# A change to a kernel

A Trainium2 kernel in Tile for eight cores. Each change is traced through the code before it is run; then its result is given, and at the end why.

## The inputs

From the reference program:

~~~python
kernel_name = 'mk_prb_d2_jaxref_r8_ee9512'
~~~

The reference program's inputs, by name, type and shape, before any split over the cores:

~~~text
L0_attn_x: bfloat16 [8, 512, 128]
L0_attn_kernel: bfloat16 [3, 16, 128, 64]
L0_attn_WO: bfloat16 [1, 1024, 128]
L0_ffn_W_r: bfloat16 [128, 128]
L0_ffn_W_k: bfloat16 [128, 128]
L0_ffn_W_v: bfloat16 [128, 128]
L0_ffn_mu_r: bfloat16 [128]
L0_ffn_mu_k: bfloat16 [128]
L1_attn_Wq: bfloat16 [256, 128]
L1_attn_Wk: bfloat16 [256, 128]
L1_attn_Wv: bfloat16 [128, 128]
L1_attn_Wo: bfloat16 [128, 128]
L1_attn_gamma: bfloat16 [16]
L1_attn_beta: bfloat16 [16]
L1_ffn_router_w: bfloat16 [8, 128]
L1_ffn_w1: bfloat16 [8, 128, 512]
L1_ffn_b1: bfloat16 [8, 512]
L1_ffn_w2: bfloat16 [8, 512, 128]
L1_ffn_b2: bfloat16 [8, 128]
~~~

## The kernel

This version passes the check below. Parts that the changes do not touch are left out, as marked.

~~~python
import concourse.bass as bass
import concourse.tile as tile
from concourse import mybir
from concourse.masks import make_identity
F32 = mybir.dt.float32
BF = mybir.dt.bfloat16
I32 = mybir.dt.int32
ALU = mybir.AluOpType
ACT = mybir.ActivationFunctionType
AX = mybir.AxisListType
ET = mybir.EngineType
S = 512
C = 128
H0 = 16
D0 = 64
E = 8
HID = 512
CAP = 129
ROUNDS = 7
# ... lines 20 to 23 left out
def kernel(tc, ins, outs):
    nc = tc.nc
    out = outs[0]
    x_in = ins["L0_attn_x"]
    V, A, T, G = nc.vector, nc.scalar, nc.tensor, nc.gpsimd
    with (
# ... lines 30 to 41 stand in the diff
            return ap.rearrange("p a b -> p (a b)")
        x_sb = cp.tile([128, 4, C], BF, name="x_sb")
        ker = ins["L0_attn_kernel"]
        wq = cp.tile([128, H0, D0], BF, name="wq")
        wk = cp.tile([128, H0, D0], BF, name="wk")
        wv = cp.tile([128, H0, D0], BF, name="wv")
# ... lines 48 to 51 left out
        nc.sync.dma_start(out=wk[:, 0:HG], in_=kv[1][:, 0:HG])
        nc.scalar.dma_start(out=wq[:, HG:], in_=kv[0][:, HG:])
        nc.sync.dma_start(out=wk[:, HG:], in_=kv[1][:, HG:])
        nc.sync.dma_start(out=wv[:, 0:8], in_=kv[2][:, 0:8])
        nc.sync.dma_start(out=wv[:, 8:16], in_=kv[2][:, 8:16])
        wsm = cp.tile([128, 3, C], BF, name="wsm")
# ... lines 58 to 67 stand in the diff
            nc.sync.dma_start(out=wo0[64 * hh:64 * hh + 64, :, :], in_=wo_v[hh])
        w1qk = cp.tile([128, 4, C], BF, name="w1qk")
        nc.sync.dma_start(out=w1qk[:, 0:2, :], in_=ins["L1_attn_Wq"].rearrange("(i p) c -> p i c", p=128))
        nc.sync.dma_start(out=w1qk[:, 2:4, :], in_=ins["L1_attn_Wk"].rearrange("(i p) c -> p i c", p=128))
        w1vo = cp.tile([128, 2, C], BF, name="w1vo")
        nc.sync.dma_start(out=w1vo[:, 0, :], in_=ins["L1_attn_Wv"][:, :])
        nc.sync.dma_start(out=w1vo[:, 1, :], in_=ins["L1_attn_Wo"][:, :])
        rw = cp.tile([E, C], BF, name="rw")
        nc.sync.dma_start(out=rw[:], in_=ins["L1_ffn_router_w"][:, :])
        w1 = cp.tile([128, E, HID], BF, name="w1")
        w1b = cp.tile([128, E, HID], BF, name="w1b")
        w1_v = ins["L1_ffn_w1"].rearrange("e d h -> d e h")
        nc.sync.dma_start(out=w1[:], in_=w1_v)
        nc.sync.dma_start(out=w1b[:], in_=w1_v[127:128].to_broadcast([128, E, HID]))
        w2 = cp.tile([128, E, 4, C], BF, name="w2")
        nc.sync.dma_start(out=w2[:], in_=ins["L1_ffn_w2"].rearrange("e (k p) d -> p e k d", p=128))
        b2p = cp.tile([128, C], BF, name="b2p")
        ms = tc.manual_schedule(engines={ET.PE, ET.Activation, ET.DVE, ET.Pool})
        ms.__enter__()
        ident = cp.tile([128, 128], BF, name="ident")
        make_identity(nc, ident[:])
        nhalf = cp.tile([128, 4], F32, name="nhalf")
        G.memset(nhalf[:], -0.5)
        onesf = cp.tile([128, 128], F32, name="onesf")
# ... lines 92 to 97 stand in the diff
        def sumsq(grp):
            hs = slice(0, HG) if grp == 0 else slice(HG, H0)
            n = (HG if grp == 0 else H0 - HG) * D0
            for i, w in enumerate([wq, wk]):
                junk = wp.tile([128, 1024], BF, name="junk", tag="junk")
                A.activation(out=junk[:, 0:n], in_=flat(w[:, hs]), func=ACT.Square, accum_out=ssq[:, grp, i:i + 1])
        def guard(grp):
            p = mm()
# ... lines 106 to 108 left out
        def both():
            V.tensor_tensor(out=safe[:, 2:3], in0=safe[:, 0:1], in1=safe[:, 1:2], op=ALU.mult)
        sumsq(0)
        def ln_stats(src, n):
            st = wp.tile([128, 4, 6], F32, name="st")
            mv = wp.tile([128, 4, 2], F32, name="mv")
# ... lines 115 to 118 left out
            ve = wp.tile([128, 4], F32, name="ve")
            V.tensor_scalar(out=ve[:, 0:n], in0=mv[:, 0:n, 1], scalar1=1e-5, scalar2=None, op0=ALU.add)
            rs = wp.tile([128, 4], F32, name="rs")
            G.tensor_tensor(out=rs[:, 0:n], in0=ve[:, 0:n], in1=nhalf[:, 0:n], op=ALU.pow)
            return mv, rs
        def ln_apply(src, n, mv, rs, xn):
            for t in range(n):
                V.tensor_scalar(out=xn[:, t, :], in0=src[t], scalar1=mv[:, t, 0:1], scalar2=rs[:, t:t + 1], op0=ALU.subtract, op1=ALU.mult)
        wqs = cp.tile([128, H0, D0], BF, name="wqs")
# ... lines 128 to 135 stand in the diff
        ln_apply(src0, 4, mv0, rs0, xn)
        sumsq(1)
        tp = mmb()
        for t in range(4):
            T.transpose(tp[:, 128 * t:128 * t + 128], xn[:, t, :], ident[:])
        V.tensor_copy(out=xnT[:, 2:2 + S], in_=tp[:])
        xcur = xnT[:, 2:2 + S]
        SC = 1.0 / (D0 * D0 * H0)
        v_sb = cp.tile([128, 4, H0, D0 + 1], BF, name="v_sb")
        G.memset(v_sb[:, :, :, D0:D0 + 1], 1.0)
# ... lines 146 to 169 stand in the diff
            scs[u] = []
            for c in range(2):
                sc = big()
                for w in range(2):
                    kt = 2 * c + w
                    for hh in range(2):
                        lo = 64 * hh
                        T.matmul(sc[:, hh, 256 * w:256 * w + 256], lhsT=kT[lo:lo + 64, j, 128 * kt:128 * kt + 128], rhs=qT[lo:lo + 64, j, 256 * half:256 * half + 256], start=True, stop=True)
                scs[u].append(sc)
        def expo(u):
            eT = wp.tile([128, 2, 2, 512], BF, name="eT", tag="eT", bufs=3)
            for c in range(2):
# ... lines 182 to 221 stand in the diff
        def fold_o():
            G.tensor_scalar(out=flat(wos[:]), in0=flat(wo0[:]), scalar1=safe[:, 2:3], scalar2=None, op0=ALU.mult)
        def pool_consts():
# ... lines 225 to 234 stand in the diff
            G.memset(v1[:, :, :, 8:9], 1.0)
            G.memset(b2p[:], 0.0)
            for e in range(E):
                nc.gpsimd.dma_start(out=b2p[16 * e:16 * e + 1, :], in_=ins["L1_ffn_b2"][e:e + 1, :])
# ... lines 239 to 254 stand in the diff
        om = cp.tile([128, 2], F32, name="om")
        mur, muk, gam, bet = (cols[:, i:i + 1] for i in range(4))
        def columns():
            for i in range(2):
                V.tensor_copy(out=grow[:, i], in_=rows[:, 2 * C + 16 * i:2 * C + 16 * i + 16].unsqueeze(1).to_broadcast([1, 8, 16]))
            p = mm()
            for i, r in enumerate([rows[:, 0:C], rows[:, C:2 * C], flat(grow[:, 0]), flat(grow[:, 1])]):
                T.matmul(p[:, i:i + 1], lhsT=r, rhs=ones1[:], start=True, stop=True)
            V.tensor_copy(out=cols[:], in_=p[:, 0:4])
            for o in range(2):
                V.tensor_scalar(out=gb[:, o, :], in0=cols[:, 2:4], scalar1=par[:, o:o + 1], scalar2=None, op0=ALU.mult)
            V.tensor_scalar(out=om[:], in0=cols[:, 0:2], scalar1=-1.0, scalar2=1.0, op0=ALU.mult, op1=ALU.add)
        wrT = cp.tile([128, 2, C], BF, name="wrT")
        wkT = cp.tile([128, 2, C], BF, name="wkT")
        wvT = cp.tile([128, C], BF, name="wvT")
        def ffn_weights():
            t_ = mmb()
            for i in range(3):
                T.transpose(t_[:, 128 * i:128 * i + 128], wsm[:, i, :], ident[:])
            for i, (mu, w) in enumerate([(mur, wrT), (muk, wkT)]):
                V.tensor_scalar(out=w[:, 0, :], in0=t_[:, 128 * i:128 * i + 128], scalar1=mu, scalar2=None, op0=ALU.mult)
                V.tensor_scalar(out=w[:, 1, :], in0=t_[:, 128 * i:128 * i + 128], scalar1=om[:, i:i + 1], scalar2=None, op0=ALU.mult)
            V.tensor_scalar(out=wvT[:], in0=t_[:, 256:384], scalar1=0.5, scalar2=None, op0=ALU.mult)
        th = cp.tile([128, 512], F32, name="th")
        kr = cp.tile([128, 512], BF, name="kr")
# ... lines 280 to 290 stand in the diff
            T.matmul(kp[:], lhsT=wkT[:, 1, :], rhs=xnT[:, 1:1 + S], start=False, stop=True)
            V.tensor_scalar(out=kr[:], in0=kp[:], scalar1=0.0, scalar2=None, op0=ALU.max)
            G.tensor_tensor(out=ka[:], in0=kr[:], in1=kr[:], op=ALU.mult)
        def ffn_v():
            vp = mm()
            for t in range(4):
                T.matmul(vp[:, 128 * t:128 * t + 128], lhsT=ka[:, 128 * t:128 * t + 128], rhs=wvT[:], start=True, stop=True)
            V.scalar_tensor_tensor(out=resid[:], in0=th[:], scalar=1.0, in1=vp[:], op0=ALU.add, op1=ALU.mult)
        w1qkT = cp.tile([128, 4 * C], BF, name="w1qkT")
        wvo = cp.tile([128, 264], BF, name="wvo")
        def l1_weights_a():
            p = mm()
            for i in range(4):
                T.matmul(p[:, 128 * i:128 * i + 128], lhsT=w1qk[:, i, :], rhs=cent[:], start=True, stop=True)
            V.tensor_copy(out=w1qkT[:], in_=p[:])
        def l1_weights_b():
            t_ = mmb()
            for i in range(2):
                T.transpose(t_[:, 128 * i:128 * i + 128], w1vo[:, i, :], ident[:])
            T.transpose(t_[:, 256:264], rw[:], ident[0:8, 0:8])
            V.tensor_copy(out=wvo[:], in_=t_[:, 0:264])
        flag = cp.tile([1, 1], I32, name="flag")
        def set_flag():
            V.tensor_scalar(out=flag[:], in0=safe[0:1, 2:3], scalar1=-1.0, scalar2=1.0, op0=ALU.mult, op1=ALU.add)
        def fallback(fv):
# ... lines 316 to 319 left out
            with tc.If(fv == 1, preferred_fallthrough_block=False):
                with tc.For_i(0, 8 * 128, 128) as woff, tc.For_i(0, S, 128) as toff:
# ... lines 322 to 337 left out
                    for hh in range(2):
# ... lines 339 to 352 left out
                        for kt in range(4):
                            T.matmul(a_[:, 0:65], lhsT=pT[:, 128 * kt:128 * kt + 128], rhs=vs[:, kt, 65 * hh:65 * hh + 65], start=(kt == 0), stop=(kt == 3))
                        rec = wp.tile([128, 1], F32, name="recs", bufs=1)
                        V.reciprocal(out=rec[:], in_=a_[:, 64:65])
                        V.tensor_scalar(out=aps_[:, lo_:lo_ + 64], in0=a_[:, 0:64], scalar1=rec[:], scalar2=None, op0=ALU.mult)
                    tp_ = mmb()
                    T.transpose(tp_[:, 0:128], aps_[:], ident[:])
                    aT = wp.tile([128, 128], BF, name="aT", bufs=1)
                    V.tensor_copy(out=aT[:], in_=tp_[:, 0:128])
                    p = mm()
                    T.matmul(p[:, 0:128], lhsT=aT[:], rhs=ws[:, 2, :], start=True, stop=True)
                    V.tensor_tensor(out=xrf[:, bass.ds(toff, 128)], in0=xrf[:, bass.ds(toff, 128)], in1=p[:, 0:128], op=ALU.add)
        x1 = cp.tile([128, 4, C], F32, name="x1")
        x2T = cp.tile([128, S], BF, name="x2T")
        x2o = cp.tile([128, S], BF, name="x2o")
        xn2 = cp.tile([128, 4, C], BF, name="xn2")
        pr = cp.tile([128, S], F32, name="pr")
        qn = cp.tile([128, 2, 2, S], BF, name="qn")
        kn = cp.tile([128, 2, S], BF, name="kn")
        yat = cp.tile([128, 4, 128], BF, name="yat")
        yT = cp.tile([128, S], BF, name="yT")
        hT = cp.tile([128, E, 4, S], BF, name="hT")
        lnst = {}
        def cs(h):
# ... lines 377 to 389 stand in the diff
        def l1_x2T(h):
            t_ = mmb()
            for t in range(2):
# ... lines 393 to 426 stand in the diff
            for t in range(2):
                T.matmul(p[:, t, :], lhsT=x2T[:, 256 * h + 128 * t:256 * h + 128 * t + 128], rhs=w1qkT[:], start=True, stop=True)
            sq = wp.tile([128, 2, 512], BF, name="sq", tag="sq")
            A.activation(out=sq[:], in_=p[:], func=ACT.Square, scale=0.25)
            qks[h] = (p, sq)
        def qk_stats(h):
            p, sq = qks[h]
            va = wp.tile([128, 64], F32, name="va")
            V.tensor_reduce(out=va[:], in_=sq[:].rearrange("p t (g f) -> p (t g) f", f=16), axis=AX.X, op=ALU.add)
            V.tensor_scalar(out=va[:], in0=va[:], scalar1=1e-5, scalar2=None, op0=ALU.add)
            yy = wp.tile([128, 64], F32, name="yy")
# ... lines 438 to 444 stand in the diff
                G.tensor_tensor(out=yy[:], in0=yy[:], in1=t1[:], op=ALU.mult)
            qks[h] = (p, yy)
        def qk_norm(h):
            p, yy = qks[h]
# ... lines 449 to 468 stand in the diff
                T.matmul(p[:, 128 * t:128 * t + 128], lhsT=x2T[:, 256 * h + 128 * t:256 * h + 128 * t + 128], rhs=wvo[:, 0:128], start=True, stop=True)
            V.tensor_copy(out=v1[:, 2 * h:2 * h + 2, :, 0:8], in_=p[:, 0:256].rearrange("p (t n d) -> p t n d", t=2, n=16))
        def expert(e, h):
            p = big()
            pv = p[:].rearrange("p a (b c) -> p (a b) c", b=2)
            for k in range(4):
                T.matmul(pv[:, k, :], lhsT=w1[:, e, 128 * k:128 * k + 128], rhs=x2o[:, cs(h)], start=True, stop=True)
            A.activation(out=hT[:, e, :, cs(h)], in_=pv, func=ACT.Gelu)
        sqs = {}
        def sqtile(h, hf, gp, kind):
            t0 = 2 * h
            if kind == "d":
                n, blocks = 256, [(0, t0, t0, 1), (128, t0 + 1, t0 + 1, 1)]
            elif kind == "l":
                n, blocks = 128, [(0, t0, t0 + 1, 1)]
            else:
                n, blocks = 256, [(0, kind, t0, 2)]
            p = big()
            for o in range(2):
                for col, st, q0, nq in blocks:
                    for w in range(2):
                        r0 = 32 * (2 * gp + w)
                        T.matmul(p[:, w, o * n + col:o * n + col + 128 * nq], lhsT=kn[r0:r0 + 32, hf, 128 * st:128 * st + 128], rhs=qn[r0:r0 + 32, hf, o, 128 * q0:128 * (q0 + nq)], start=True, stop=True)
            s_ = wp.tile([128, 2, 2, n], BF, name="s%s" % kind, tag="s%s" % kind)
            A.activation(out=s_[:].rearrange("p a b c -> p a (b c)"), in_=p[:, :, 0:2 * n], func=ACT.Square, scale=0.25)
            if kind == "d":
                sv = s_[:].rearrange("p a b (t c) -> p (a b t) c", c=128)
                G.affine_select(out=sv, in_=sv, pattern=[[0, 8], [1, 128]], compare_op=ALU.is_ge, fill=0.0, base=0, channel_multiplier=-1)
            sqs[h, hf, gp, kind] = s_
        def sqav(h, hf, gp, a):
            t0 = 2 * h
            d, l_ = sqs[h, hf, gp, "d"], sqs[h, hf, gp, "l"]
            for w in range(2):
                for o in range(2):
                    hd = 8 * hf + 2 * (2 * gp + w) + o
                    for t in range(2):
                        for st in range(t0 + t + 1):
                            if st < t0:
                                l = sqs[h, hf, gp, st][:, w, o, 128 * t:128 * t + 128]
                            elif st == t0 + t:
                                l = d[:, w, o, 128 * t:128 * t + 128]
                            else:
# ... lines 511 to 517 stand in the diff
            V.reciprocal(out=den[:], in_=den[:])
            V.tensor_tensor(out=yat[:, 2 * h:2 * h + 2].rearrange("p t (n d) -> p t n d", d=8), in0=a[:, :, :, 0:8], in1=den[:].unsqueeze(3).to_broadcast([128, 2, 16, 8]), op=ALU.mult)
            t_ = mmb()
            for t in range(2):
                T.transpose(t_[:, 128 * t:128 * t + 128], yat[:, 2 * h + t], ident[:])
            V.tensor_copy(out=yT[:, cs(h)], in_=t_[:, 0:256])
        lo = cp.tile([128, 1], F32, name="lo")
        thr = cp.tile([128, 1], F32, name="thr")
        cmpj = cp.tile([128, S], BF, name="cmpj")
        def search(r):
            if r == 0:
                V.memset(lo[:], 0.0)
                V.tensor_copy(out=thr[:], in_=jst[:, 0:1])
            cnt = wp.tile([128, 1], F32, name="cnt")
            V.tensor_scalar(out=cmpj[:], in0=pr[:], scalar1=thr[:], scalar2=0.0, op0=ALU.is_ge, op1=ALU.add, accum_out=cnt[:])
            ind = wp.tile([128, 1], BF, name="ind")
            V.tensor_scalar(out=ind[:], in0=cnt[:], scalar1=float(CAP) - 0.5, scalar2=None, op0=ALU.is_ge)
            n = mm()
            T.matmul(n[:, 0:1], lhsT=bdf, rhs=ind[:], start=True, stop=True)
            V.scalar_tensor_tensor(out=lo[:], in0=n[:, 0:1], scalar=float(17.0 ** -(r + 1)), in1=lo[:], op0=ALU.mult, op1=ALU.add)
            if r + 1 < ROUNDS:
                V.tensor_tensor(out=thr[:], in0=lo[:], in1=jst[:, r + 1:r + 2], op=ALU.add)
        gT = cp.tile([128, S], BF, name="gT")
        gt = cp.tile([128, 4, E], F32, name="gt")
        def gates():
            V.scalar_tensor_tensor(out=gT[:], in0=pr[:], scalar=lo[:], in1=pr[:], op0=ALU.is_ge, op1=ALU.mult)
            t_ = mmb()
            for t in range(4):
                T.transpose(t_[:, 128 * t:128 * t + 128], gT[:, 128 * t:128 * t + 128], ident[:])
            V.tensor_copy(out=gt[:], in_=t_[:].rearrange("p (t e j) -> p t e j", t=4, e=8)[:, :, :, 0])
        mine = cp.tile([128, 4, C], BF, name="mine")
        def attn_add(h):
            p = mm()
            for t in range(2):
                c0 = 256 * h + 128 * t
                T.matmul(p[:, 128 * t:128 * t + 128], lhsT=yT[:, c0:c0 + 128], rhs=wvo[:, 128:256], start=True, stop=False)
                T.matmul(p[:, 128 * t:128 * t + 128], lhsT=gT[:, c0:c0 + 128], rhs=b2p[:], start=False, stop=True)
            x1h = flat(x1[:, 2 * h:2 * h + 2])
            V.tensor_tensor(out=x1h, in0=p[:, 0:256], in1=x1h, op=ALU.add)
        def ypair(h, e0):
            p = big()
            for w in range(2):
                for t in range(2):
                    c0 = 256 * h + 128 * t
                    for k in range(4):
                        T.matmul(p[:, w, 128 * t:128 * t + 128], lhsT=hT[:, e0 + w, k, c0:c0 + 128], rhs=w2[:, e0 + w, k, :], start=(k == 0), stop=(k == 3))
            for w in range(2):
# ... lines 565 to 586 stand in the diff
            return lambda: projq(j)
# ... lines 588 to 696 stand in the diff
~~~

## The check

Each version is built for the chip and then run in the instruction-level simulator with its race detector on. The run must end, and the outputs must be finite and agree with the reference within bounds. A version can fail by a data race, a semaphore race, a deadlock, NaN or inf, wrong values, a read of memory that it has not written, or a refusal by the build. The simulator fills memory that was never written with NaN and refuses most reads of bytes that still belong to an earlier tile. Tile gives a tile its slot at its first write; tiles of one tag take their slots in the order in which the code first writes them, while other ready work may be reordered; a deadlock over slots is found when the kernel is built. The race detector takes semaphore waits and drains, with what follows from them, as order. Queue order serves between TensorE's matmuls and transposes, except in the row-tile case below; on another engine it does not order a compute instruction's write after an earlier compute instruction's read, whatever the distance. It also counts as data races, when nothing orders them, two engines on one PSUM bank and 32-partition quadrant, reads included; two matmuls from different row tiles of one tiling mode into one bank and quadrant; and two Pool instructions in which different Q7 cores both read or both write the same 16 partitions, the cores being counted from each operand's start partition. A wait on an engine's compute instruction covers its earlier compute instructions. Most reads of SBUF or PSUM bytes last written under another tensor's name are refused, padding included.

## Change 1, to the kernel above

~~~diff
--- before.py
+++ after.py
@@ -30,12 +30,12 @@
         tc.sbuf_pool(name="const", bufs=1) as cp,
         tc.sbuf_pool(name="work", bufs=2) as wp,
         tc.psum_pool(name="psA", bufs=3) as psA,
-        tc.psum_pool(name="psM", bufs=2) as psM,
+        tc.psum_pool(name="psM", bufs=1) as psM,
     ):
-        def mm():
-            return psM.tile([128, 512], F32, name="mm", tag="mm")
-        def mmb():
-            return psM.tile([128, 512], BF, name="mmb", tag="mm")
+        def mm(tag="y"):
+            return psM.tile([128, 512], F32, name="mm", tag=tag)
+        def mmb(tag="y"):
+            return psM.tile([128, 512], BF, name="mmb", tag=tag)
         def big():
             return psA.tile([128, 2, 512], F32, name="sc", tag="sc")
         def flat(ap):
@@ -58,10 +58,10 @@
         for i, n in enumerate(["L0_ffn_W_r", "L0_ffn_W_k", "L0_ffn_W_v"]):
             nc.sync.dma_start(out=wsm[:, i, :], in_=ins[n][:, :])
         rows = cp.tile([1, 2 * C + 32], BF, name="rows")
-        nc.sync.dma_start(out=rows[:, 0:C], in_=ins["L0_ffn_mu_r"][None, :])
-        nc.sync.dma_start(out=rows[:, C:2 * C], in_=ins["L0_ffn_mu_k"][None, :])
-        nc.sync.dma_start(out=rows[:, 2 * C:2 * C + 16], in_=ins["L1_attn_gamma"][None, :])
-        nc.sync.dma_start(out=rows[:, 2 * C + 16:2 * C + 32], in_=ins["L1_attn_beta"][None, :])
+        nc.gpsimd.dma_start(out=rows[:, 0:C], in_=ins["L0_ffn_mu_r"][None, :])
+        nc.gpsimd.dma_start(out=rows[:, C:2 * C], in_=ins["L0_ffn_mu_k"][None, :])
+        nc.gpsimd.dma_start(out=rows[:, 2 * C:2 * C + 16], in_=ins["L1_attn_gamma"][None, :])
+        nc.gpsimd.dma_start(out=rows[:, 2 * C + 16:2 * C + 32], in_=ins["L1_attn_beta"][None, :])
         wo0 = cp.tile([128, 8, C], BF, name="wo0")
         wo_v = ins["L0_attn_WO"][0].rearrange("(d j hh) m -> hh d j m", j=8, hh=2)
         for hh in range(2):
@@ -92,6 +92,21 @@
         G.memset(onesf[:], 1.0)
         xnT = cp.tile([128, S + 2], BF, name="xnT")
         G.memset(xnT[:, 0:2], 0.0)
+        ones1 = cp.tile([1, 1], BF, name="ones1")
+        identf = cp.tile([128, 128], F32, name="identf")
+        bd = cp.tile([128, 8, 16], BF, name="bd")
+        bdf = flat(bd[:])
+        cent = cp.tile([128, 128], BF, name="cent")
+        par = cp.tile([128, 2], F32, name="par")
+        wide = cp.tile([128, 8], F32, name="wide")
+        jst = cp.tile([128, ROUNDS], F32, name="jst")
+        jv = cp.tile([128, 1], F32, name="jv")
+        ii = cp.tile([128, 1], I32, name="ii")
+        m127 = cp.tile([128, 2], F32, name="m127")
+        G.memset(bd[:], 1.0)
+        G.affine_select(out=bd[:], in_=bd[:], pattern=[[-16, 8], [0, 16]], compare_op=ALU.is_ge, fill=0.0, base=0, channel_multiplier=1)
+        G.affine_select(out=bd[:], in_=bd[:], pattern=[[16, 8], [0, 16]], compare_op=ALU.is_ge, fill=0.0, base=15, channel_multiplier=-1)
+        G.iota(ii[:], pattern=[[0, 1]], base=0, channel_multiplier=1)
         ssq = cp.tile([128, 2, 2], F32, name="ssq")
         safe = cp.tile([128, 3], F32, name="safe")
         lim = -1.0 if FORCE_SAFE else 2.0 * GUARD * 65536.0 / 128.0
@@ -128,8 +143,19 @@
         def fold_q(grp, eng):
             hs = slice(0, HG) if grp == 0 else slice(HG, H0)
             eng.tensor_scalar(out=flat(wqs[:, hs]), in0=flat(wq[:, hs]), scalar1=safe[:, grp:grp + 1], scalar2=None, op0=ALU.mult)
+        def dve_consts():
+            V.scalar_tensor_tensor(out=cent[:], in0=bdf, scalar=-1.0 / 16, in1=ident[:], op0=ALU.mult, op1=ALU.add)
+            V.tensor_copy(out=wide[:], in_=bd[:, :, 0])
+            for o in range(2):
+                V.tensor_reduce(out=par[:, o:o + 1], in_=wide[:, o:8:2], axis=AX.X, op=ALU.add)
+            V.tensor_scalar(out=ii[:], in0=ii[:], scalar1=15, scalar2=None, op0=ALU.bitwise_and)
+            V.tensor_copy(out=jv[:], in_=ii[:])
+            V.tensor_scalar(out=jv[:], in0=jv[:], scalar1=1.0, scalar2=None, op0=ALU.add)
+            for r in range(ROUNDS):
+                V.tensor_scalar(out=jst[:, r:r + 1], in0=jv[:], scalar1=float(17.0 ** -(r + 1)), scalar2=None, op0=ALU.mult)
         src0 = [x_sb[:, t, :] for t in range(4)]
         mv0, rs0 = ln_stats(src0, 4)
+        dve_consts()
         guard(0)
         fold_q(0, V)
         xn = cp.tile([128, 4, C], BF, name="xn0")
@@ -146,24 +172,28 @@
         qT = cp.tile([128, 8, S], BF, name="qT")
         kT = cp.tile([128, 8, S], BF, name="kT")
         attnT = cp.tile([128, 8, S], BF, name="attnT")
+        pend = []
         def projq(j):
             p = mm()
             T.matmul(p[:], lhsT=flat(wqs[:, 2 * j:2 * j + 2, :]), rhs=xcur, start=True, stop=True)
-            V.tensor_copy(out=qT[:, j, :], in_=p[:])
+            pend.append(lambda: V.tensor_copy(out=qT[:, j, :], in_=p[:]))
         def projk(j):
             p = mm()
             T.matmul(p[:], lhsT=flat(wk[:, 2 * j:2 * j + 2, :]), rhs=xcur, start=True, stop=True)
-            (A.copy if j == 0 else V.tensor_copy)(out=kT[:, j, :], in_=p[:])
+            pend.append(lambda: (A.copy if j == 0 else V.tensor_copy)(out=kT[:, j, :], in_=p[:]))
+        def projv(kt):
+            p = mm()
+            T.matmul(p[:], lhsT=xnT[:, 2 + 128 * kt:2 + 128 * kt + 128], rhs=flat(wv[:, 8:16, :]), start=True, stop=True)
+            pend.append(lambda: V.tensor_copy(out=v_sb[:, kt, 8:16, 0:D0], in_=p[:].rearrange("p (a b) -> p a b", a=8)))
+        def copies():
+            while pend:
+                pend.pop(0)()
         def projv2(kt0, copy):
             p = big()
             for w in range(2):
                 T.matmul(p[:, w], lhsT=xnT[:, 2 + 128 * (kt0 + w):130 + 128 * (kt0 + w)], rhs=flat(wv[:, 0:8, :]), start=True, stop=True)
             copy(out=v_sb[:, kt0:kt0 + 2, 0:8, 0:D0], in_=p[:].rearrange("p t (a b) -> p t a b", a=8))
-        def projv(half, kt):
-            p = mm()
-            T.matmul(p[:], lhsT=xnT[:, 2 + 128 * kt:2 + 128 * kt + 128], rhs=flat(wv[:, 8 * half:8 * half + 8, :]), start=True, stop=True)
-            V.tensor_copy(out=v_sb[:, kt, 8 * half:8 * half + 8, 0:D0], in_=p[:].rearrange("p (a b) -> p a b", a=8))
-        units = [(j, h) for j in range(5) for h in range(2)] + [(j, 0) for j in range(5, 8)] + [(j, 1) for j in range(5, 8)]
+        units = [(j, h) for j in range(4) for h in range(2)] + [(j, 0) for j in range(4, 8)] + [(j, 1) for j in range(4, 8)]
         eTs, aps, scs = {}, {}, {}
         def score(u):
             j, half = units[u]
@@ -182,40 +212,35 @@
                 A.activation(out=eT[:, c], in_=scs[u][c][:], func=ACT.Exp, scale=SC)
             eTs[u] = eT
             del scs[u]
-        def av(u):
+        xt = {}
+        def av_pe(u):
             j, half = units[u]
             eT = eTs.pop(u)
-            a = mm()
+            a = mm("x")
+            xt[u] = a
             for hh in range(2):
                 for qt in range(2):
                     o = 65 * (2 * hh + qt)
                     for kt in range(4):
                         lo = 256 * (kt % 2) + 128 * qt
                         T.matmul(a[:, o:o + 65], lhsT=eT[:, kt // 2, hh, lo:lo + 128], rhs=v_sb[:, kt, 2 * j + hh, :], start=(kt == 0), stop=(kt == 3))
-            av4 = a[:, 0:260].rearrange("p (h q c) -> p h q c", h=2, q=2)
+        def av_norm(u):
+            av4 = xt[u][:, 0:260].rearrange("p (h q c) -> p h q c", h=2, q=2)
             rec = wp.tile([128, 2, 2], F32, name="rec", tag="rec")
             V.reciprocal(out=rec[:], in_=av4[:, :, :, D0])
             ap = wp.tile([128, 2, 2 * D0], BF, name="ap", tag="ap", bufs=3)
             V.tensor_tensor(out=ap[:].rearrange("p q (h d) -> p h q d", h=2), in0=av4[:, :, :, 0:D0], in1=rec[:].unsqueeze(3).to_broadcast([128, 2, 2, D0]), op=ALU.mult)
             aps[u] = ap
-        def tpo(u):
-            j, half = units[u]
+        tps = {}
+        def tp_pe(u, host=None):
             ap = aps.pop(u)
-            t_ = mmb()
+            t_ = xt[host][:, 384:512].bitcast(BF) if host is not None else mmb("y")[:, 0:256]
             for q in range(2):
                 T.transpose(t_[:, 128 * q:128 * q + 128], ap[:, q, :], ident[:])
-            V.tensor_copy(out=attnT[:, j, 256 * half:256 * half + 256], in_=t_[:, 0:256])
-        ones1 = cp.tile([1, 1], BF, name="ones1")
-        identf = cp.tile([128, 128], F32, name="identf")
-        bd = cp.tile([128, 8, 16], BF, name="bd")
-        bdf = flat(bd[:])
-        cent = cp.tile([128, 128], BF, name="cent")
-        par = cp.tile([128, 2], F32, name="par")
-        wide = cp.tile([128, 8], F32, name="wide")
-        jst = cp.tile([128, ROUNDS], F32, name="jst")
-        jv = cp.tile([128, 1], F32, name="jv")
-        ii = cp.tile([128, 1], I32, name="ii")
-        m127 = cp.tile([128, 2], F32, name="m127")
+            tps[u] = t_
+        def tp_copy(u):
+            j, half = units[u]
+            V.tensor_copy(out=attnT[:, j, 256 * half:256 * half + 256], in_=tps.pop(u))
         xr = cp.tile([128, 4, C], F32, name="xr")
         v1 = cp.tile([128, 4, 16, 9], BF, name="v1")
         wos = cp.tile([128, 8, C], BF, name="wos")
@@ -225,10 +250,6 @@
             G.memset(ones1[:], 1.0)
             G.tensor_copy(out=xr[:], in_=x_sb[:])
             make_identity(nc, identf[:])
-            G.memset(bd[:], 1.0)
-            G.affine_select(out=bd[:], in_=bd[:], pattern=[[-16, 8], [0, 16]], compare_op=ALU.is_ge, fill=0.0, base=0, channel_multiplier=1)
-            G.affine_select(out=bd[:], in_=bd[:], pattern=[[16, 8], [0, 16]], compare_op=ALU.is_ge, fill=0.0, base=15, channel_multiplier=-1)
-            G.iota(ii[:], pattern=[[0, 1]], base=0, channel_multiplier=1)
             G.memset(m127[:], 1.0)
             G.affine_select(out=m127[:, 0:1], in_=m127[:, 0:1], pattern=[[0, 1]], compare_op=ALU.is_ge, fill=0.0, base=126, channel_multiplier=-1)
             G.affine_select(out=m127[:, 1:2], in_=m127[:, 1:2], pattern=[[0, 1]], compare_op=ALU.is_ge, fill=0.0, base=-127, channel_multiplier=1)
@@ -239,16 +260,6 @@
             for e in range(E):
                 G.tensor_tensor(out=w1[:, e, :], in0=w1[:, e, :], in1=w1b[:, e, :], op=ALU.subtract)
             nc.gpsimd.dma_start(out=w1[127:128, :, :], in_=ins["L1_ffn_b1"][None, :, :])
-        def dve_consts():
-            V.scalar_tensor_tensor(out=cent[:], in0=bdf, scalar=-1.0 / 16, in1=ident[:], op0=ALU.mult, op1=ALU.add)
-            V.tensor_copy(out=wide[:], in_=bd[:, :, 0])
-            for o in range(2):
-                V.tensor_reduce(out=par[:, o:o + 1], in_=wide[:, o:8:2], axis=AX.X, op=ALU.add)
-            V.tensor_scalar(out=ii[:], in0=ii[:], scalar1=15, scalar2=None, op0=ALU.bitwise_and)
-            V.tensor_copy(out=jv[:], in_=ii[:])
-            V.tensor_scalar(out=jv[:], in0=jv[:], scalar1=1.0, scalar2=None, op0=ALU.add)
-            for r in range(ROUNDS):
-                V.tensor_scalar(out=jst[:, r:r + 1], in0=jv[:], scalar1=float(17.0 ** -(r + 1)), scalar2=None, op0=ALU.mult)
         cols = cp.tile([128, 4], F32, name="cols")
         grow = cp.tile([1, 2, 8, 16], BF, name="grow")
         gb = cp.tile([128, 2, 2], F32, name="gb")
@@ -280,11 +291,11 @@
         ka = cp.tile([128, 512], BF, name="ka")
         resid = cp.tile([128, 512], F32, name="resid")
         def ffn_r():
-            zp = mm()
+            zp = mm("y")
             for t in range(4):
                 T.matmul(zp[:, 128 * t:128 * t + 128], lhsT=xnT[:, 2 + 128 * t:130 + 128 * t], rhs=wrT[:, 0, :], start=True, stop=False)
                 T.matmul(zp[:, 128 * t:128 * t + 128], lhsT=xnT[:, 1 + 128 * t:129 + 128 * t], rhs=wrT[:, 1, :], start=False, stop=True)
-            A.activation(out=th[:], in_=zp[:], func=ACT.Tanh, scale=0.5)
+            pend.append(lambda: A.activation(out=th[:], in_=zp[:], func=ACT.Tanh, scale=0.5))
         def ffn_k():
             kp = mm()
             T.matmul(kp[:], lhsT=wkT[:, 0, :], rhs=xcur, start=True, stop=False)
@@ -377,13 +388,17 @@
             return slice(256 * h, 256 * h + 256)
         def base(h):
             G.tensor_tensor(out=flat(xr[:, 2 * h:2 * h + 2]), in0=resid[:, cs(h)], in1=flat(xr[:, 2 * h:2 * h + 2]), op=ALU.add)
-        def l1_wo(h):
-            op = mm()
+        wop = {}
+        def wo_mm(h, js):
+            if h not in wop:
+                wop[h] = [mm(g) for g in (("y",) if h == 0 else ("y",))][0]
+            op = wop[h]
             for t in range(2):
                 lo_ = 256 * h + 128 * t
-                for j in range(8):
+                for j in js:
                     T.matmul(op[:, 128 * t:128 * t + 128], lhsT=attnT[:, j, lo_:lo_ + 128], rhs=wos[:, j, :], start=(j == 0), stop=(j == 7))
-            V.tensor_tensor(out=flat(x1[:, 2 * h:2 * h + 2]), in0=flat(xr[:, 2 * h:2 * h + 2]), in1=op[:, 0:256], op=ALU.add)
+        def wo_add(h):
+            V.tensor_tensor(out=flat(x1[:, 2 * h:2 * h + 2]), in0=flat(xr[:, 2 * h:2 * h + 2]), in1=wop[h][:, 0:256], op=ALU.add)
             lnst[h] = ln_stats([x1[:, 2 * h + t, :] for t in range(2)], 2)
         def l1_norm(h):
             ln_apply([x1[:, 2 * h + t, :] for t in range(2)], 2, *lnst[h], xn2[:, 2 * h:2 * h + 2])
@@ -393,34 +408,37 @@
                 T.transpose(t_[:, 128 * t:128 * t + 128], xn2[:, 2 * h + t, :], ident[:])
             V.tensor_copy(out=x2T[:, cs(h)], in_=t_[:, 0:256])
             V.tensor_scalar(out=x2o[:, cs(h)], in0=t_[:, 0:256], scalar1=m127[:, 0:1], scalar2=m127[:, 1:2], op0=ALU.mult, op1=ALU.add)
-        lgs = {}
-        def l1_router(h):
+        lgs = []
+        def l1_router():
             lp = mm()
-            for t in range(2):
-                T.matmul(lp[:, 8 * t:8 * t + 8], lhsT=x2T[:, 256 * h + 128 * t:256 * h + 128 * t + 128], rhs=wvo[:, 256:264], start=True, stop=True)
-            lpv = lp[:, 0:16].rearrange("p (t e) -> p t e", t=2)
-            mx4 = wp.tile([128, 2], F32, name="mx4")
+            for t in range(4):
+                T.matmul(lp[:, 8 * t:8 * t + 8], lhsT=x2T[:, 128 * t:128 * t + 128], rhs=wvo[:, 256:264], start=True, stop=True)
+            lpv = lp[:, 0:32].rearrange("p (t e) -> p t e", t=4)
+            mx4 = wp.tile([128, 4], F32, name="mx4")
             V.tensor_reduce(out=mx4[:], in_=lpv, axis=AX.X, op=ALU.max)
-            lg = wp.tile([128, 2, E], F32, name="lg")
-            V.tensor_tensor(out=lg[:], in0=lpv, in1=mx4[:].unsqueeze(2).to_broadcast([128, 2, E]), op=ALU.subtract)
+            lg = wp.tile([128, 4, E], F32, name="lg")
+            V.tensor_tensor(out=lg[:], in0=lpv, in1=mx4[:].unsqueeze(2).to_broadcast([128, 4, E]), op=ALU.subtract)
             A.activation(out=lg[:], in_=lg[:], func=ACT.Tanh, scale=0.5)
-            lgs[h] = lg
-        def l1_router2(h):
-            lg = lgs[h]
-            rd = wp.tile([128, 2, E], F32, name="rd")
+            lgs.append(lg)
+        def l1_router2():
+            lg = lgs[0]
+            rd = wp.tile([128, 4, E], F32, name="rd")
             V.tensor_scalar(out=rd[:], in0=lg[:], scalar1=-1.0, scalar2=1.0, op0=ALU.mult, op1=ALU.add)
             V.reciprocal(out=rd[:], in_=rd[:])
             V.scalar_tensor_tensor(out=lg[:], in0=lg[:], scalar=1.0, in1=rd[:], op0=ALU.add, op1=ALU.mult)
-            sm = wp.tile([128, 2], F32, name="sm")
+            sm = wp.tile([128, 4], F32, name="sm")
             V.tensor_reduce(out=sm[:], in_=lg[:], axis=AX.X, op=ALU.add)
             V.reciprocal(out=sm[:], in_=sm[:])
-            prb = wp.tile([128, 2, E, 16], F32, name="prb")
-            for t in range(2):
-                V.tensor_scalar(out=prb[:, t], in0=lg[:, t].unsqueeze(2).to_broadcast([128, E, 16]), scalar1=sm[:, t:t + 1], scalar2=None, op0=ALU.mult)
-            pp = mm()
-            for t in range(2):
+            V.tensor_tensor(out=lg[:], in0=lg[:], in1=sm[:].unsqueeze(2).to_broadcast([128, 4, E]), op=ALU.mult)
+            prb = wp.tile([128, 4, E, 16], F32, name="prb")
+            V.tensor_copy(out=prb[:], in_=lg[:].unsqueeze(3).to_broadcast([128, 4, E, 16]))
+            lgs.append(prb)
+        def l1_router3():
+            prb = lgs[1]
+            pp = mm("x")
+            for t in range(4):
                 T.transpose(pp[:, 128 * t:128 * t + 128], flat(prb[:, t]), identf[:])
-            V.tensor_copy(out=pr[:, cs(h)], in_=pp[:, 0:256])
+            V.tensor_copy(out=pr[:], in_=pp[:])
         qks = {}
         def qk_proj(h):
             p = big()
@@ -438,7 +456,7 @@
             t1 = wp.tile([128, 64], F32, name="t1")
             V.tensor_scalar(out=t1[:].bitcast(I32), in0=va[:].bitcast(I32), scalar1=1, scalar2=None, op0=ALU.arith_shift_right)
             G.tensor_scalar(out=yy[:].bitcast(I32), in0=t1[:].bitcast(I32), scalar1=-1.0, scalar2=float(0x5F3759DF), op0=ALU.mult, op1=ALU.add)
-            for _ in range(3):
+            for _ in range(2):
                 G.tensor_tensor(out=t1[:], in0=yy[:], in1=yy[:], op=ALU.mult)
                 G.tensor_tensor(out=t1[:], in0=t1[:], in1=va[:], op=ALU.mult)
                 G.tensor_scalar(out=t1[:], in0=t1[:], scalar1=-0.5, scalar2=1.5, op0=ALU.mult, op1=ALU.add)
@@ -449,20 +467,19 @@
             qk = wp.tile([128, 2, 512], BF, name="qk", tag="qk")
             V.tensor_tensor(out=qk[:].rearrange("p t (g f) -> p (t g) f", f=16), in0=p[:].rearrange("p t (g f) -> p (t g) f", f=16), in1=yy[:].unsqueeze(2).to_broadcast([128, 64, 16]), op=ALU.mult)
             qks[h] = qk
-        def qk_out(h):
+        def qk_out(h, z):
             qk = qks[h]
-            for z in range(2):
-                t_ = mmb()
-                tv = t_[:].rearrange("p (i t c) -> p i t c", i=2, t=2)
-                for i in range(2):
-                    for t in range(2):
-                        T.transpose(tv[:, i, t, :], qk[:, t, 256 * z + 128 * i:256 * z + 128 * i + 128], ident[:])
-                tf = t_[:].rearrange("p (i c) -> p i c", i=2)
-                if z == 0:
-                    for o in range(2):
-                        V.tensor_scalar(out=qn[:, :, o, cs(h)], in0=tf, scalar1=gb[:, o, 0:1], scalar2=gb[:, o, 1:2], op0=ALU.mult, op1=ALU.add)
-                else:
-                    V.tensor_scalar(out=kn[:, :, cs(h)], in0=tf, scalar1=gam, scalar2=bet, op0=ALU.mult, op1=ALU.add)
+            t_ = mmb()
+            tv = t_[:].rearrange("p (i t c) -> p i t c", i=2, t=2)
+            for i in range(2):
+                for t in range(2):
+                    T.transpose(tv[:, i, t, :], qk[:, t, 256 * z + 128 * i:256 * z + 128 * i + 128], ident[:])
+            tf = t_[:].rearrange("p (i c) -> p i c", i=2)
+            if z == 0:
+                for o in range(2):
+                    V.tensor_scalar(out=qn[:, :, o, cs(h)], in0=tf, scalar1=gb[:, o, 0:1], scalar2=gb[:, o, 1:2], op0=ALU.mult, op1=ALU.add)
+            else:
+                V.tensor_scalar(out=kn[:, :, cs(h)], in0=tf, scalar1=gam, scalar2=bet, op0=ALU.mult, op1=ALU.add)
         def l1_v(h):
             p = mm()
             for t in range(2):
@@ -511,7 +528,7 @@
                                 l = l_[:, w, o, :]
                             T.matmul(a[:, t, hd, :], lhsT=l, rhs=v1[:, st, hd, :], start=(st == 0), stop=(st == t0 + t))
         def avtile():
-            return mm()[:, 0:288].rearrange("p (t n c) -> p t n c", t=2, n=16)
+            return mm("x")[:, 0:288].rearrange("p (t n c) -> p t n c", t=2, n=16)
         def l1_attn_out(h, a):
             den = wp.tile([128, 2, 16], F32, name="den")
             V.tensor_scalar(out=den[:], in0=a[:, :, :, 8], scalar1=1e-5, scalar2=None, op0=ALU.add)
@@ -565,22 +582,27 @@
                 for t in range(2):
                     dst = mine if e0 + w == E - 1 else x1
                     V.scalar_tensor_tensor(out=dst[:, 2 * h + t, :], in0=p[:, w, 128 * t:128 * t + 128], scalar=gt[:, 2 * h + t, e0 + w:e0 + w + 1], in1=x1[:, 2 * h + t, :], op0=ALU.mult, op1=ALU.add)
-        def gather(h, eng):
-            every = cp.tile([128, 8, 2 * C], BF, name="every%d" % h)
+        def gather(t0, n, eng):
+            every = cp.tile([128, 8, n * C], BF, name="every%d" % t0)
             with tc.collective(replica_groups=[list(range(8))], shared_outs=[every[:]], sems=1) as cc:
                 (recv,) = cc.sems
-                cc.remote_dma_broadcast_einops(every[:], flat(mine[:, 2 * h:2 * h + 2]), remote_sem=recv, repeat="R p f -> S p R f")
+                cc.remote_dma_broadcast_einops(every[:], flat(mine[:, t0:t0 + n]), remote_sem=recv, repeat="R p f -> S p R f")
                 cc.wait_inc(recv, 16, acquire=[every[:]])
             ov = out.rearrange("r (t p) c -> p r t c", p=128)
-            for r in range(8):
-                eng(r).dma_start(out=ov[:, r, 2 * h:2 * h + 2], in_=every[:, r, :].rearrange("p (t c) -> p t c", t=2))
+            for r in range(0, 8, 2):
+                for t in range(n):
+                    eng(r).dma_start(out=ov[:, r:r + 2, t0 + t], in_=every[:, r:r + 2, 128 * t:128 * t + 128])
         projq(0)
-        projk(0)
+        copies()
+        p = mm("x")
+        T.matmul(p[:], lhsT=flat(wk[:, 0:2, :]), rhs=xcur, start=True, stop=True)
+        A.copy(out=kT[:, 0, :], in_=p[:])
         projv2(0, A.copy)
         projv2(2, V.tensor_copy)
         score(0)
         guard(1)
         both()
+        set_flag()
         fold_q(1, G)
         pool_consts()
         def q(j):
@@ -588,109 +610,132 @@
         def k(j):
             return lambda: projk(j)
         def v(kt):
-            return lambda: projv(1, kt)
+            return lambda: projv(kt)
         fills = {
             0: ([q(1)], [k(1)]),
-            1: ([q(2)], []),
-            2: ([k(2)], [v(0)]),
-            3: ([q(3)], []),
-            4: ([k(3)], [v(1)]),
-            5: ([q(4)], [v(2)]),
-            6: ([k(4)], [v(3)]),
-            7: ([q(5)], [k(5)]),
-            8: ([q(6)], []),
-            9: ([k(6)], [q(7)]),
-            10: ([k(7)], [fold_o, dve_consts]),
-            11: ([], [set_flag, columns, ffn_weights]),
-            12: ([], [ffn_k, ffn_r, l1_weights_a]),
-            13: ([], [ffn_v, l1_weights_b]),
-            14: ([], [lambda: l1_wo(0)]),
-            15: ([lambda: l1_norm(0)], [lambda: l1_x2T(0)]),
+            1: ([q(2)], [v(0)]),
+            2: ([k(2)], []),
+            3: ([q(3)], [v(1)]),
+            4: ([k(3)], [q(4)]),
+            5: ([k(4)], [v(2)]),
+            6: ([q(5)], [k(5)]),
+            7: ([q(6)], [k(6)]),
+            8: ([v(3)], [q(7)]),
+            9: ([k(7)], []),
+            10: ([columns], [fold_o]),
+            11: ([ffn_weights], [l1_weights_a]),
+            12: ([l1_weights_b], [ffn_r]),
+            13: ([ffn_k], []),
+            14: ([], []),
+            15: ([], []),
         }
         for u in range(16):
-            if u == 12:
+            if u == 10:
                 fv = nc.values_load(flag[0:1, 0:1], min_val=0, max_val=1)
                 fallback(fv)
-            if u == 14:
+            expo(u)
+            if u == 13:
+                ffn_v()
                 base(0)
                 base(1)
-            expo(u)
-            if u >= 2:
-                tpo(u - 2)
+            if u == 15:
+                l1_norm(0)
             if u >= 1:
-                av(u - 1)
+                av_pe(u - 1)
+            if u == 14:
+                wo_mm(0, range(8))
             for f in fills[u][0]:
                 f()
+            if u >= 2:
+                tp_pe(u - 2, u - 1)
+            if u == 15:
+                l1_x2T(0)
             if u + 1 < 16:
                 score(u + 1)
+            if u >= 1:
+                av_norm(u - 1)
+            copies()
+            if u >= 2:
+                tp_copy(u - 2)
+            if u == 14:
+                wo_add(0)
             for f in fills[u][1]:
                 f()
-        av(15)
-        tpo(14)
+            copies()
         expert(0, 0)
-        tpo(15)
-        l1_wo(1)
+        av_pe(15)
+        tp_pe(14, 15)
+        av_norm(15)
+        tp_copy(14)
         expert(1, 0)
+        tp_pe(15)
+        tp_copy(15)
+        wo_mm(1, range(8))
+        wo_add(1)
+        expert(2, 0)
         qk_proj(0)
+        expert(3, 0)
+        l1_v(0)
+        qk_stats(0)
+        expert(4, 0)
         l1_norm(1)
         l1_x2T(1)
-        qk_stats(0)
-        l1_router(0)
-        l1_router(1)
-        expert(2, 0)
+        expert(5, 0)
+        l1_router()
+        l1_router2()
+        expert(6, 0)
+        qk_norm(0)
+        l1_router3()
+        expert(7, 0)
+        search(0)
         qk_proj(1)
-        l1_router2(0)
-        l1_router2(1)
-        expert(3, 0)
-        search(0)
-        qk_norm(0)
-        expert(4, 0)
+        qk_out(0, 0)
         search(1)
-        qk_stats(1)
-        qk_out(0)
-        l1_v(0)
-        expert(5, 0)
-        search(2)
-        expert(6, 0)
-        qk_norm(1)
-        expert(7, 0)
-        search(3)
-        qk_out(1)
-        l1_v(1)
+        qk_out(0, 1)
         blocks = [(hf, gp) for hf in range(2) for gp in range(2)]
         a = avtile()
+        mid = {0: [lambda: search(2)], 1: [lambda: qk_stats(1), lambda: search(3)], 2: [lambda: l1_v(1)], 3: [lambda: search(4), lambda: qk_norm(1)]}
         for i, b in enumerate(blocks):
             for kind in ["d", "l"]:
                 sqtile(0, *b, kind)
             if i > 0:
                 sqav(0, *blocks[i - 1], a)
-            if 4 + i < ROUNDS:
-                search(4 + i)
-        for kind in ["d", 0, 1, "l"]:
-            sqtile(1, *blocks[0], kind)
+            for f in mid[i]:
+                f()
+        expert(0, 1)
+        qk_out(1, 0)
+        expert(1, 1)
+        qk_out(1, 1)
         sqav(0, *blocks[3], a)
         l1_attn_out(0, a)
-        gates()
+        search(5)
+        expert(2, 1)
         a = avtile()
-        ys = {0: [], 1: [lambda: attn_add(0), lambda: ypair(0, 0)], 2: [lambda: ypair(0, 2)], 3: [lambda: ypair(0, 4)]}
+        ys = {
+            0: [lambda: search(6)],
+            1: [gates, lambda: attn_add(0), lambda: ypair(0, 0)],
+            2: [lambda: ypair(0, 2), lambda: ypair(0, 4)],
+            3: [lambda: ypair(0, 6), lambda: ypair(1, 0)],
+        }
         for i, b in enumerate(blocks):
+            for kind in ["d", 0, 1, "l"]:
+                sqtile(1, *b, kind)
             if i > 0:
-                for kind in ["d", 0, 1, "l"]:
-                    sqtile(1, *b, kind)
                 sqav(1, *blocks[i - 1], a)
             for f in ys[i]:
                 f()
-        expert(0, 1)
-        expert(1, 1)
+        expert(3, 1)
         sqav(1, *blocks[3], a)
+        expert(4, 1)
+        gather(0, 2, lambda r: nc.sync)
         l1_attn_out(1, a)
-        ypair(0, 6)
-        gather(0, lambda r: nc.sync)
         attn_add(1)
-        for e in range(2, E, 2):
-            expert(e, 1)
-            expert(e + 1, 1)
-            ypair(1, e - 2)
+        ypair(1, 2)
+        expert(5, 1)
+        expert(6, 1)
+        ypair(1, 4)
+        expert(7, 1)
         ypair(1, 6)
-        gather(1, lambda r: nc.sync if r % 2 == 0 else nc.scalar)
+        gather(2, 1, lambda r: nc.sync)
+        gather(3, 1, lambda r: nc.scalar if r % 4 else nc.sync)
         ms.__exit__(None, None, None)
~~~

### Trace

1. Hunks in order.
- Pools: `psM` drops to `bufs=1`; `mm`/`mmb` take tag "y" (default) or "x".
- `rows` loads move to the gpsimd queue.
- Constant tiles (`bd`, `ii` and others) are declared earlier, and Pool builds `bd` and `ii` there.
- `dve_consts` moves before `guard(0)`.
- `projq`, `projk`, `projv` defer their copies to `pend`; `units` is reordered.
- `av` splits into `av_pe`/`av_norm`, `tpo` into `tp_pe`/`tp_copy`, with a host region in the "x" bank.
- `ffn_r` defers its Tanh; `l1_wo` splits into `wo_mm`/`wo_add`.
- The router handles four tiles in three parts; the Newton loop goes from 3 trips to 2; `qk_out` takes `z`.
- `avtile` uses "x"; `gather(t0, n, eng)` now covers a tile range.
- The driver, `fills` and the tail are rewritten.

2. PSUM space. `psA` is `[128, 2, 512]` F32, 4 KiB, so two banks times 3 is 6. "x" and "y" take one bank each. Total is 8 banks, which the Trainium skill's PSUM page gives as the whole memory. It fits exactly.

3. Constants. `dve_consts` reads `bdf`, `ident`, `ii`. `make_identity`, `G.memset(bd[:], 1.0)`, two `affine_select` calls and `G.iota(ii[:], ...)` are all written before it. `ones1` is filled in `pool_consts`, before `columns` at u=10. `cent` is ready before `l1_weights_a`. This closes.

4. Does a deferred copy deadlock the single "y" slot? At u=0: `q(1)` writes y, `score(1)`, `copies()`, then `k(1)` writes y, `copies()`. At u=8: `v(3)` writes y, `copies()`, `q(7)`, `copies()`. At u=10 `columns` reads its own tile at once, with `pend` empty. At u=12 `l1_weights_b` copies out at once; later `ffn_r` writes y and the closing `copies()` issues the Tanh. Each read stands before the next first write, so the slot frees.

5. The "x" slot. The start-up `p = mm("x")` is read by `A.copy`. At u=2, `av_pe(1)` opens x, `tp_pe(0, 1)` writes `xt[1][:,384:512].bitcast(BF)`, then `av_norm(1)` and `tp_copy(0)` read it. The next x tile starts at u=3. 128 fp32 columns give 256 bf16 columns, and columns 0 to 259 do not overlap 384 onward. A bf16 transpose clears the bank's bits, as the skill's PSUM page says, but each `av_pe` accumulation has ended by then. `ap` for unit 0 comes from `av_norm(0)` at u=1. This closes.

6. Unit order. Half 0 ends at u=11 with j=7. `tp_copy(11)` runs at u=13, and `wo_mm(0, range(8))` runs at u=14. For u=9, unit (5,0) needs q(5) and k(5), both placed at u=6. For u=11, `score(11)` is issued at u=10 and needs k(7), copied at u=9. `v(3)` covers heads 8 to 15, first needed by `av_pe(8)` at u=9; its copy is at u=8. All are written in time.

7. The FFN chain, whose order was rewritten. `fills[12]` is `([l1_weights_b], [ffn_r])`; `fills[13]` is `([ffn_k], [])`. The driver has, after `expo(u)`, `if u == 13:` then `ffn_v()`, `base(0)`, `base(1)`. Only afterwards come `av_pe(u - 1)` and `for f in fills[u][0]: f()`. Is `ka` written when `ffn_v` reads it?
- `ffn_v` issues `T.matmul(vp[:, ...], lhsT=ka[:, ...], rhs=wvT[:], ...)`.
- The writer is `G.tensor_tensor(out=ka[:], in0=kr[:], in1=kr[:], op=ALU.mult)`, inside `ffn_k`.
- Trips 0 to 12 call no `ffn_k`; a walk of every entry finds it only at 13. Before the loop the calls are projections, guards and `pool_consts`, whose printed lines do not touch `ka`.

So at u=13 `ffn_v` comes first and `ffn_k` second. Before the change, `ffn_k` was in `fills[12]` and `ffn_v` in `fills[13]`, which gave the write first.

8. Could scheduling reverse the two? Tile derives dependencies from the traced accesses in program order. Here the read is traced before the write, so the later write can only become a write-after-read. TensorE, VectorE and Pool are also under `manual_schedule`, which holds the code's order. The matmul reads a tile with no earlier write, and so with no slot yet from a first write. The fallback at u=10 has left-out lines, but its printed ones write `xrf`, not `ka`, and it sits in a conditional.

9. Other inputs of `ffn_v`: `th` comes from the Tanh at u=12 and `wvT` from `ffn_weights` at u=11. Those are in time, so `ka` alone is unwritten.

10. Tail, briefly. `l1_x2T(0)` at u=15 has its `l1_norm(0)` above it. `tp_pe(15)` takes y after `wo_add(0)` and `l1_x2T(0)` have read theirs. `l1_router3` takes x after `tp_copy(14)`. The `sqav` tile holds x until `l1_attn_out`, while `search`, `qk_out`, `l1_v` and `gates` use y with immediate reads. `qk_proj(1)` holds one `big` slot to `qk_norm(1)`, which leaves two for the squares.

11. Sums and gathers. `ypair(1, 0)` precedes `attn_add(1)`, but both add into `x1`, and the result goes to `mine` only at expert 7. `gather(0, 2)` follows `ypair(0, 6)`. `gather(2, 1)` and `gather(3, 1)` follow `ypair(1, 6)`. The strips cover rows r, r+1 for r = 0, 2, 4, 6 and each t. These close. Two Newton trips reduce precision, a numerical question that does not come first.

12. Weighing. The one certain fault is the read of `ka` before its only visible write, on every schedule, in the unconditional path. It precedes any numerical comparison and any race, and even a NaN from those bytes would be a consequence of this read. The forecast is a read of memory that was never written, caught at `ffn_v`'s first matmul or when the build meets a tile read before its first write.

Verdict before the run: it reads memory that it has not written, or goes out of bounds (chance of passing: 3 in 100).

### Result

The version read memory that it had not written, or went out of bounds.

~~~text
concourse.bass_interp.WorkerFailure: Worker process crashed during simulation: 1 (exit code 1), 2 (exit code 1), 3 (exit code 1), 4 (exit code 1), 5 (exit code 1), 6 (exit code 1), 7 (exit code 1), 8 (exit code 1)
Worker 1 raised RuntimeError: Attempt to read data for sbuf tensor ka_243 (id: 62) accessed memory that's uninitialized
(The other workers' errors are in this exception's `raised`, and on stderr.)
~~~

## Trying a fix

Step 7 found it: the message's `ka_243`, uninitialized in worker 1, is the `ka` that `ffn_v` reads at `if u == 13:` before `fills[13]` runs `ffn_k`. The write must come first; trip 14 supplies that and still precedes `wo_add(0)`. No other printed place has this slip.

~~~diff
--- before.py
+++ after.py
@@ -635,5 +635,5 @@
                 fallback(fv)
             expo(u)
-            if u == 13:
+            if u == 14:
                 ffn_v()
                 base(0)
~~~

`ffn_k` at trip 13 now writes `ka` before `ffn_v` reads it at trip 14. There `ffn_v` takes the single "y" slot and its VectorE read frees it before `wo_mm(0, range(8))`, and both `base` calls precede `wo_add(0)`. PSUM stays at 8 banks. The remaining risk is what the first stop hid: the rewritten tail, two Newton trips, and three gathers in place of two. Chance of passing: 85 in 100.

The patched version passed the check.

The run confirms that the order `ffn_k` at trip 13, `ffn_v` at trip 14 passes, together with everything that the first stop hid; the patched version was not run on a chip. It cures the fault: the write is now traced before the read. It gives up one trip of distance, since `ffn_v` and both `base` calls now stand in the same trip as `wo_mm(0, range(8))` and `wo_add(0)`.

## Why change 1 failed

The rule is the check's own: a version fails by a read of memory that it has not written. A dependency follows the traced order, so a write traced after a read cannot feed it. Before the change the order of the `fills` entries kept the producer one trip ahead.

A chip would be harmed too, by the code (not run): the matmul would multiply leftover SBUF bytes, and `resid` would go through `base` into `xr` and `x1`.

The trace in hindsight. Step 7 decided it, by walking every `fills` entry and comparing trip 13's early call with `ffn_k`'s place. Its list of the calls before the loop leaves out, among others, `score(0)`, `both()`, `set_flag()` and `fold_q(1, G)`, none of which writes `ka`.

Step 8 rested on assumed behaviour of `manual_schedule`, and steps 7 and 8 touched left-out lines, limiting themselves to printed ones. Step 12 left open whether the build or the simulator would object; the workers crashed during simulation. Step 11's doubt about two Newton trips is settled for the check, since the patched version keeps them and passed. No second fault showed.

To carry over. When a stage pipeline is re-slotted partly through a fill table and partly through hard-coded `if u == ...` calls, list the calls of each trip in execution order and check that every producer, such as `ffn_k`, is traced before its consumer, such as `ffn_v`.
